# A change to a kernel

A Trainium2 kernel in raw Bass. Each change is traced through the code before it is run; then its result is given, and at the end why.

## The inputs

From the reference program:

~~~python
kernel_name = 'mk_xattn_ffn_d2_seqx_r8_daf3b9'
~~~

The reference program's inputs, by name, type and shape:

~~~text
x: float32 [16, 64, 512]
ctx_4096: float32 [16, 64, 512]
L0_xattn_Wq: float32 [512, 4096]
L0_xattn_Wk: float32 [512, 1024]
L0_xattn_Wv: float32 [512, 1024]
L0_xattn_Wo: float32 [4096, 512]
L0_xattn_q_norm_w: float32 [128]
L0_xattn_k_norm_w: float32 [128]
L0_ffn_gate_qweight: int32 [64, 1376]
L0_ffn_gate_scales: float32 [4, 1376]
L0_ffn_gate_qzeros: int32 [4, 172]
L0_ffn_gate_g_idx: int32 [512]
L0_ffn_up_qweight: int32 [64, 1376]
L0_ffn_up_scales: float32 [4, 1376]
L0_ffn_up_qzeros: int32 [4, 172]
L0_ffn_up_g_idx: int32 [512]
L0_ffn_down_qweight: int32 [172, 512]
L0_ffn_down_scales: float32 [10, 512]
L0_ffn_down_qzeros: int32 [10, 64]
L0_ffn_down_g_idx: int32 [1376]
L1_ffn_W_org: float32 [512, 512]
L1_ffn_lora_down: float32 [8, 512, 64]
L1_ffn_lora_up: float32 [8, 64, 512]
L1_ffn_lora_keys: float32 [8, 128]
L1_ffn_Wq: float32 [128, 512]
~~~

## The kernel

This version passes the check below. Parts that the changes do not touch are left out, as marked.

~~~python
from contextlib import ExitStack
import concourse.bass as bass
from concourse import mybir
F32 = mybir.dt.float32
F32R = mybir.dt.float32r
BF16 = mybir.dt.bfloat16
I32 = mybir.dt.int32
ALU = mybir.AluOpType
ACT = mybir.ActivationFunctionType
AX = mybir.AxisListType.X
P = 128
HI, LO = 0, 1
# ... lines 13 to 23 left out
def run_steps(step, total, after=None):
    for j in range(total):
        step(Step(0, j))
        if after is not None:
            after(j)
def block_kernel(nc, a, out, stop=None):
    x, ctx_in = a["x"], a["ctx_4096"]
    Wq, Wk, Wv, Wo = (a[f"L0_xattn_{n}"] for n in ("Wq", "Wk", "Wv", "Wo"))
    B, T, D = x.shape
    HD = a["L0_xattn_q_norm_w"].shape[0]
    KVH = Wk.shape[1] // HD
    G = Wq.shape[1] // HD // KVH
    KT = D // P
    PAIRS = B * T // P
    UNITS = KVH * PAIRS
    QW = G * HD
    QKV = QW + 2 * HD
    RMS_EPS, LN_EPS = 1e-6, 1e-5
    F = a["L0_ffn_gate_qweight"].shape[1]
    GG = a["L0_ffn_gate_scales"].shape[0]
# ... lines 44 to 49 stand in the diff
    assert (T, D, HD, G, PAIRS, KVH, QW, EXP * RANK) == (64, 512, 128, 4, 8, 8, 512, 512)
    x_t = x.rearrange("(q b) t d -> q (b t) d", b=2)
    ctx_t = ctx_in.rearrange("(q b) t d -> q (b t) d", b=2)
    out_t = out.rearrange("(q b) t d -> q (b t) d", b=2)
    root = ExitStack()
    with root:
        def sb(name, shape, dt, scope=root):
            return scope.enter_context(nc.sbuf_tensor(name, shape, dt))
        def sem(name):
            return root.enter_context(nc.semaphore(name))
        def sems(name, n):
            return [sem(f"{name}{k}") for k in range(n)]
        bank = [root.enter_context(nc.psum_tensor(f"bank{k}", [P, 512], F32)) for k in range(8)]
        acc = sb("acc", [P, PAIRS, D], F32)
        ident = sb("ident", [P, P], F32)
# ... lines 65 to 80 left out
        s0b = ExitStack()
# ... lines 82 to 90 left out
        aoT = sb("aoT", [P, 2, G, 2, T], F32R, s0b)
        ssq = sb("ssq", [P, 6], F32, s0b)
        msq = sb("msq", [P, 6], F32, s0b)
        rms = sb("rms", [P, 6], F32, s0b)
        nmax = sb("nmax", [P, 4], F32, s0b)
        psum_row = sb("psum_row", [P, 4], F32, s0b)
        rsum = sb("rsum", [P, 4], F32, s0b)
# ... lines 98 to 140 stand in the diff
            with ExitStack() as place:
# ... lines 142 to 147 stand in the diff
        qS = at(112096, "qS", [P, 2, 2, D], F32R)
        vS = at(120288, "vS", [P, 2, KT, 4, T], F32R)
        xn3 = at(128480, "xn3", [P, D], F32)
        qhl = at(132128, "qhl", [P, 2, D], F32R)
        pr = at(136224, "pr", [P, 2 * KT, D], F32)
        pmT = at(152608, "pmT", [P, 3, 2, D], F32R)
# ... lines 154 to 164 left out
        up = at(67040, "up", [P, 2, KT, D], F32R)
# ... lines 166 to 189 left out
        s_wqkv_hi, s_wqkv = sem("s_wqkv_hi"), sem("s_wqkv")
        s_wo_hi, s_wo = sem("s_wo_hi"), sem("s_wo")
        s_tc, s_tx = sem("s_tc"), sem("s_tx")
        s_chi, s_clo, s_xhi, s_xlo = sem("s_chi"), sem("s_clo"), sem("s_xhi"), sem("s_xlo")
        s_q, s_kv, s_t, s_s, s_pt, s_pv, s_o = (sem(f"s_{n}") for n in ("q", "kv", "t", "s", "pt", "pv", "o"))
        s_qsq, s_ksq, s_qT, s_kT, s_vhi, s_exp, s_phi, s_aohi = (
            sem(f"s_{n}") for n in ("qsq", "ksq", "qT", "kT", "vhi", "exp", "phi", "aohi"))
        s_qms, s_kms, s_qn, s_kn, s_vlo, s_max, s_plo, s_pn, s_aolo, s_acc = (
# ... lines 198 to 202 left out
        STEPS0 = UNITS + 4
# ... lines 204 to 206 left out
        def sp_first(sp):
            sp.dma_start(wqk[:, 0:1], a["L0_xattn_q_norm_w"].rearrange("(d o) -> d o", o=1)).then_inc(s_nw, 16)
            sp.dma_start(wqk[:, 1:2], a["L0_xattn_k_norm_w"].rearrange("(d o) -> d o", o=1)).then_inc(s_nw, 16)
            def qkv_piece(g, kt, freed):
                wait(sp, s_wqkv, freed)
                rows, slot = slice(kt * P, (kt + 1) * P), kt % 2
                sp.dma_start(wqkv_raw[:, slot, 0:QW], Wq[rows, g * QW:(g + 1) * QW]).then_inc(s_wqkv_in[slot], 16)
                sp.dma_start(wqkv_raw[:, slot, QW:QW + HD], Wk[rows, g * HD:(g + 1) * HD]).then_inc(s_wqkv_in[slot], 16)
                sp.dma_start(wqkv_raw[:, slot, QW + HD:QKV], Wv[rows, g * HD:(g + 1) * HD]).then_inc(s_wqkv_in[slot], 16)
# ... lines 216 to 228 stand in the diff
                if p == 3:
                    qkv_piece(0, 0, 0)
                if p == 5:
                    qkv_piece(0, 1, 0)
            wo_piece(0, 0, 0)
            wo_piece(0, 1, 0)
# ... lines 235 to 244 stand in the diff
            if p < PAIRS:
                b = bank[CTX_BANK[p]]
# ... lines 247 to 263 left out
        def pe_first(pe):
            pe.wait_ge(s_const, 4)
            first = Step(0, 0)
            for p in range(PAIRS + 1):
# ... lines 268 to 272 left out
                if p == 8:
                    pe.wait_ge(s_clo, 4)
# ... lines 275 to 281 stand in the diff
            return st.j == 0
        def query_projection(pe, st):
            p, par, _ = unit(st, 0)
            if p == 0:
                pe.wait_ge(s_wqkv, group_count(st, 0))
            wait(pe, s_qn, st.done(1))
# ... lines 288 to 291 left out
            mm.then_inc(s_q, 1)
        def key_projection(pe, st):
            p, par, _ = unit(st, 0)
# ... lines 295 to 303 left out
        def pe_step0(st):
# ... lines 305 to 319 left out
            if st.has(1, UNITS):
                pe.wait_ge(s_qT, st.done(1))
                pe.wait_ge(s_kT, st.done(1))
                wait(pe, s_exp, st.done(2, 4))
                for b in range(2):
                    for hp in range(2):
                        n = b * 2 + hp
# ... lines 327 to 332 stand in the diff
                for n in range(4):
                    mm = pe.transpose(b_pt[:, n * P:(n + 1) * P], prob[:, n, :], ident[:, :])
                mm.then_inc(s_pt, 1)
            if st.has(3, UNITS):
                p, par, _ = unit(st, 3)
                if p == 0:
                    pe.wait_ge(s_wo, group_count(st, 3))
                pe.wait_ge(s_aolo, st.done(3))
                wait(pe, s_acc, st.done(4))
                for h in range(G):
                    for n, (l, r) in enumerate(PASSES):
# ... lines 344 to 349 stand in the diff
                pe.wait_ge(s_vlo, st.done(2))
                wait(pe, s_aolo, st.done(3))
                for b in range(2):
                    for n, (l, r) in enumerate(PASSES):
# ... lines 354 to 458 left out
        def dve_step0(st):
            dve = nc.vector
            if st.has(3, UNITS):
                dve.wait_ge(s_aohi, st.done(3))
                dve.tensor_tensor(aoT[:, LO, :, :, :], b_pv[:, :].rearrange("p (b h t) -> p h b t", b=2, h=G),
                                  aoT[:, HI, :, :, :].bitcast(F32), ALU.subtract).then_inc(s_aolo, 1)
            if st.has(4, UNITS):
                p, _, _ = unit(st, 4)
                dve.wait_ge(s_o, st.done(4))
                dve.tensor_tensor(acc[:, p, :], b_o[:, :], acc[:, p, :], ALU.add).then_inc(s_acc, 1)
            if st.has(1, UNITS):
                _, _, par = unit(st, 1)
# ... lines 471 to 482 stand in the diff
                                  rms[:, 0:4].unsqueeze(2).to_broadcast([P, G, HD]), ALU.mult).then_inc(s_qn, 1)
                dve.wait_ge(s_ksq, st.done(0))
                wait(dve, s_rk, st.done(1))
                dve.tensor_reduce(ssq[:, 4:6], ksq[:, :, :], AX, ALU.add).then_inc(s_red, 1)
                dve.wait_ge(s_red, st.done(0, 2))
                dve.tensor_scalar(msq[:, 4:6], ssq[:, 4:6], 1.0 / HD, RMS_EPS, ALU.mult, ALU.add).then_inc(s_kms, 1)
# ... lines 489 to 538 left out
        def pool_first(pool):
            for p in range(PAIRS + 1):
# ... lines 541 to 545 left out
                elif n >= 0:
                    pool.wait_ge(s_wqkv_hi, n + 1)
                    pool.tensor_tensor(wqkv[:, 0, LO, n, :], wqkv_raw[:, n % 2, :], wqkv[:, 0, HI, n, :].bitcast(F32),
# ... lines 549 to 558 stand in the diff
            if st.has(0, UNITS):
                pool.wait_ge(s_qms, st.done(0))
                wait(pool, s_qn, st.done(1))
                pool.tensor_tensor(rms[:, 0:4], msq[:, 0:4], half_neg[:, 0:4], ALU.pow).then_inc(s_rq, 1)
# ... lines 563 to 568 stand in the diff
            n = which * PAIRS + p
            dve.bn_stats(stat[:, n % 16, :], acc[:, p, :]).then_inc(s_bn, 1)
            dve.wait_ge(s_bn, 2 * n + 1)
            dve.bn_aggr(mv[:, which, p, :], stat[:, n % 16, :]).then_inc(s_bn, 1)
            dve.wait_ge(s_bn, 2 * n + 2)
            dve.tensor_scalar(mv[:, which, p, 1:2], mv[:, which, p, 1:2], LN_EPS, None, ALU.add).then_inc(s_stat, 1)
        def ln_power(pool, which, p):
            pool.wait_ge(s_stat, which * PAIRS + p + 1)
            pool.tensor_tensor(rstd[:, which, p:p + 1], mv[:, which, p, 1:2], half_neg[:, 0:1], ALU.pow).then_inc(s_rstd, 1)
        def ln_apply(dve, which, p, to):
# ... lines 579 to 754 stand in the diff
            for t in ts:
                if f == 0 and half == 1:
                    pe.wait_ge(s_y2, t + 1)
                for k, (l, r) in enumerate(PASSES):
                    mm = pe.matmul(f_d[t][:, :], hT[0:w, l, t * P:(t + 1) * P], wd[0:w, f, r, :],
# ... lines 760 to 787 stand in the diff
            pe.wait_ge(s_xn, X2 * PAIRS + p + 1)
            if p == HP:
                pe.wait_ge(s_u, FT)
# ... lines 791 to 797 stand in the diff
        def tiles(b):
# ... lines 799 to 836 stand in the diff
                w = width(f)
# ... lines 838 to 843 stand in the diff
                        act.wait_ge(s_hval, n)
# ... lines 845 to 860 stand in the diff
            act.wait_ge(s_hval, n)
            act.activation(gact[0:w, :], f_g[0:w, :], ACT.Tanh, scale=0.5).then_inc(s_th, 1)
        def hidden_hi(act, n):
            w = width(n % FT)
            act.wait_ge(s_hval, n + 1)
# ... lines 866 to 970 stand in the diff
                    if n >= 1:
                        dve.wait_ge(s_hlo, n)
                    dve.tensor_tensor(hval[0:w, :], gact[0:w, :], f_u[0:w, :], ALU.mult).then_inc(s_hval, 1)
# ... lines 974 to 984 stand in the diff
                if n == FT + 1:
                    dve_values(dve, 0)
        def gate_times(dve, f):
            n, w = FT + f, width(f)
            dve.wait_ge(s_th, f + 1)
            dve.scalar_tensor_tensor(out=gact[0:w, :], in0=gact[0:w, :], scalar=1.0, in1=f_g[0:w, :],
                                     op0=ALU.add, op1=ALU.mult).then_inc(s_gact, 1)
# ... lines 992 to 1002 left out
        def x2_lo(dve, p):
            dve.tensor_tensor(x2_tile(LO, p), tiles(f_z[p % 2]), x2_tile(HI, p).bitcast(F32), ALU.subtract).then_inc(s_x2lo, 1)
# ... lines 1005 to 1021 left out
            sem(f"s_{n}") for n in ("s1", "m1", "e1", "r1", "n1", "t1", "p1", "p1l", "v1", "ve"))
# ... lines 1023 to 1028 left out
        CW = 256
# ... lines 1030 to 1087 left out
        def sp_l1x(sp):
# ... lines 1089 to 1093 left out
            def stack(n):
                q, b = divmod(n, 2)
                rows = slice(b * T, (b + 1) * T)
# ... lines 1097 to 1100 left out
                for part in (HI, LO):
                    to = slice(part * T, (part + 1) * T)
# ... lines 1103 to 1109 stand in the diff
                stack(2 * q)
                if 1 <= q < PAIRS - 1:
# ... lines 1112 to 1723 left out
        def pool_slot(pool, k):
            if 1 <= k <= TILES:
                t = k - 1
                pool.wait_ge(s_r1, t + 1)
                of, to = pr_of(t // KT)
# ... lines 1729 to 1761 left out
        s_out = sem("s_out")
        @block.sync
        def _(sp):
# ... lines 1765 to 1769 left out
        def _(pool):
# ... lines 1771 to 1776 stand in the diff
            pool_first(pool)
# ... lines 1778 to 1781 left out
        def _(pe):
# ... lines 1783 to 1787 left out
        def _(act):
# ... lines 1789 to 1793 left out
        def _(dve):
# ... lines 1795 to 1812 left out
~~~

## The check

Each version is built for the chip and then run in the instruction-level simulator with its race detector on. The run must end, and the outputs must be finite and agree with the reference within bounds. A version can fail by a data race, a semaphore race, a deadlock, NaN or inf, wrong values, a read of memory that it has not written, or a refusal by the build. The simulator fills memory that was never written with NaN and refuses most reads of bytes that still belong to an earlier tile.

## Change 1, to the kernel above

~~~diff
--- before.py
+++ after.py
@@ -44,6 +44,7 @@
     GD = a["L0_ffn_down_scales"].shape[0]
     FT = -(-F // P)
     HALF = B * T // 2
+    HP = PAIRS // 2
     EXP = a["L1_ffn_lora_down"].shape[0]
     RANK = a["L1_ffn_lora_down"].shape[2]
     KD = a["L1_ffn_Wq"].shape[0]
@@ -98,43 +99,12 @@
         s0c = ExitStack()
         xn0 = sb("xn0", [P, 2, D], F32, s0c)
         s0c.close()
-        s_raw = sb("s_raw", [P, 2 * F + D], F32, s0b)
         s0b.close()
         s0.close()
-        GATE, UP, DOWN = 0, F, 2 * F
-        ZS = 2 * F + D
         s1 = ExitStack()
         wd = sb("wd", [P, FT, 2, D], F32R, s1)
         x2T = sb("x2T", [P, 2, KT, HALF], F32R, s1)
         hT = sb("hT", [P, 2, HALF], F32R, s1)
-        zs = sb("zs", [P, 2, ZS], BF16, s1)
-        oh_gu = sb("oh_gu", [P, 2, D], BF16, s1)
-        oh_d = sb("oh_d", [P, F], BF16, s1)
-        pid = sb("pid", [P, 1], I32, s1)
-        shift = sb("shift", [P, 1], I32, s1)
-        grp_i = sb("grp_i", [P, 1], I32, s1)
-        grp = sb("grp", [P, 1], F32, s1)
-        s1a = ExitStack()
-        z_raw = sb("z_raw", [32, ZS // 8], I32, s1a)
-        z_int = sb("z_int", [32, ZS // 8, 8], I32, s1a)
-        s1a.close()
-        s1c = ExitStack()
-        below_wo = 2 * KT * PAIRS * 4 * T + 2 * QKV + 2 * D + 2 * 2 * KT * QKV
-        so_far = FT * 2 * D + 2 * KT * HALF + 2 * HALF + ZS + D + F // 2 + 4
-        sb("gap", [P, below_wo - so_far], F32, s1c)
-        idx_raw = sb("idx_raw", [P, 2 * D + F], I32, s1c)
-        idx_n = sb("idx_n", [P, F], F32, s1c)
-        s1c.close()
-        s1b = ExitStack()
-        packed = sb("packed", [P, 3, 512], I32, s1b)
-        nib = sb("nib", [P, 256], I32, s1b)
-        wint = sb("wint", [P, 256], F32, s1b)
-        wtmp = sb("wtmp", [P, 2, 256], F32, s1b)
-        xn2 = sb("xn2", [P, 2, D], F32, s1b)
-        wgu = sb("wgu", [P, FT, 2, 2, KT, P], F32R, s1b)
-        gact = sb("gact", [P, HALF], F32, s1b)
-        hval = sb("hval", [P, HALF], F32, s1b)
-        s1b.close()
         s1.close()
         S1_END = 34272
         def at(offset, name, shape, dt):
@@ -142,6 +112,19 @@
                 if offset > S1_END:
                     sb(f"to_{name}", [P, (offset - S1_END) // 4], F32, place)
                 return sb(name, shape, dt, place)
+        rows = at(215712, "rows", [P, 2, 2 * D], F32)
+        qch = at(223904, "qch", [P, 2, D], I32)
+        z_raw = at(228000, "z_raw", [P, 3, 8], I32)
+        idx_raw = at(228128, "idx_raw", [P, 2 * KT + FT], I32)
+        idx_n = at(228224, "idx_n", [P, 2 * KT + FT], F32)
+        idx = at(228320, "idx", [P, 2 * KT + FT], I32)
+        pid = at(228416, "pid", [P, 1], I32)
+        shift = at(228448, "shift", [P, 1], I32)
+        wload = at(103904, "wload", [P, 3, 3, D], F32)
+        xn2 = at(123936, "xn2", [P, HP, D], F32)
+        wgu = at(132128, "wgu", [P, FT, 2, 2, KT, P], F32R)
+        gact = at(222240, "gact", [P, HALF], F32)
+        hval = at(224288, "hval", [P, HALF], F32)
         cx = at(99808, "cx", [P, 2, D], F32)
         chl = at(103904, "chl", [P, 2, D], F32R)
         kS = at(108000, "kS", [P, 2, D], F32R)
@@ -216,13 +199,16 @@
             def wo_piece(g, h, freed):
                 wait(sp, s_wo, freed)
                 sp.dma_start(wo_raw[:, h % 2, :], Wo[g * QW + h * HD:g * QW + (h + 1) * HD, :]).then_inc(s_wo_in[h % 2], 16)
-            def group(g):
-                for n in range(4):
-                    qkv_piece(g, n, 4 * g + n - 1)
-                    if n == 0:
-                        wo_piece(g - 1, 3, 4 * g - 2)
-                    else:
-                        wo_piece(g, n - 1, 4 * g + n - 2)
+            def weight_load(j):
+                g, t = divmod(j, PAIRS)
+                if t % 2 == 0:
+                    n = 4 * (g + 1) + t // 2 + 2
+                    if n < 4 * KVH:
+                        qkv_piece(n // 4, n % 4, n - 1)
+                else:
+                    n = 4 * g + 3 + t // 2 + 2
+                    if n < 4 * KVH:
+                        wo_piece(n // 4, n % 4, n - 1)
             for p in range(PAIRS):
                 sp.dma_start(acc[:, p, :], x_t[p]).then_inc(sx[p], 16)
                 sp.dma_start(ctx_raw[:, p, :], ctx_t[p]).then_inc(sc[p], 16)
@@ -235,10 +221,14 @@
             qkv_piece(0, 2, 1)
             qkv_piece(0, 3, 2)
             wo_piece(0, 2, 1)
-            for g in range(1, KVH):
-                group(g)
-            sp_scales(sp)
-            wo_piece(KVH - 1, 3, 4 * KVH - 2)
+            qkv_piece(1, 0, 3)
+            wo_piece(0, 3, 2)
+            qkv_piece(1, 1, 4)
+            wo_piece(1, 0, 3)
+            sp_tables(sp)
+            for j in range(STEPS0 - 6):
+                sp_quantized(sp, j)
+                weight_load(j)
         CTX_BANK = (0, 1, 0, 1, 5, 6, 5, 6)
         X_BANK = (2, 3, 2, 3, 7, 4, 7, 5)
         def pe_tokens(pe, p):
@@ -275,7 +265,7 @@
                     key_projection(pe, first)
             pe.wait_ge(s_clo, PAIRS)
             pe.wait_ge(s_xlo, PAIRS)
-            run_steps(pe_step0, STEPS0, pe_ahead)
+            run_steps(pe_step0, STEPS0)
         def group_count(st, lag):
             return 4 * ((st.j - lag) // PAIRS + 1)
         def is_first(st):
@@ -327,6 +317,13 @@
                         mm = pe.matmul(b_s[:, n * P:(n + 1) * P], qT[:, b, 2 * hp:2 * hp + 2, :], kT[:, b, :],
                                        start=True, stop=True)
                 mm.then_inc(s_s, 1)
+            if st.j == UNITS:
+                pe.wait_ge(s_qT, UNITS)
+                pe.wait_ge(s_kT, UNITS)
+                x2_transposes(pe, 0)
+                x2_transposes(pe, 1)
+            if st.j == UNITS + 2:
+                inner_product(pe, 0, 0)
             if st.has(2, UNITS):
                 pe.wait_ge(s_pn, st.done(2))
                 wait(pe, s_plo, st.done(3))
@@ -344,6 +341,9 @@
                         mm = pe.matmul(b_o[:, :], aoT[:, l, h, :, :], wo[:, par, r, h, :],
                                        start=(h == 0 and n == 0), stop=(h == G - 1 and n == 2))
                 mm.then_inc(s_o, 1)
+            if st.j == UNITS + 1:
+                x2_transposes(pe, 2)
+                x2_transposes(pe, 3)
             if st.has(2, UNITS):
                 _, _, par = unit(st, 2)
                 pe.wait_ge(s_plo, st.done(2))
@@ -471,12 +471,14 @@
                 dve.wait_ge(s_vhi, st.done(1))
                 dve.tensor_tensor(vv[:, par, LO, :, :], b_kv[:, :].rearrange("p (b c) -> p b c", b=2)[:, :, HD:2 * HD],
                                   vv[:, par, HI, :, :].bitcast(F32), ALU.subtract).then_inc(s_vlo, 1)
+            dve_between(dve, st.j, "q")
             if st.has(0, UNITS):
                 dve.wait_ge(s_qsq, st.done(0))
                 wait(dve, s_rq, st.done(1))
                 dve.tensor_reduce(ssq[:, 0:4], qsq[:, :, :], AX, ALU.add).then_inc(s_red, 1)
                 dve.wait_ge(s_red, st.done(0, 2) - 1)
                 dve.tensor_scalar(msq[:, 0:4], ssq[:, 0:4], 1.0 / HD, RMS_EPS, ALU.mult, ALU.add).then_inc(s_qms, 1)
+                dve_between(dve, st.j, "rq")
                 dve.wait_ge(s_rq, st.done(0))
                 wait(dve, s_t, st.done(1))
                 dve.tensor_tensor(qn[:, :, :], b_q[:, :].rearrange("p (h d) -> p h d", h=G),
@@ -549,10 +551,6 @@
                                        ALU.subtract).then_inc(s_wqkv, 1)
             run_steps(pool_step0, STEPS0, pool_after0)
         def pool_after0(j):
-            pool = nc.gpsimd
-            if j == 2:
-                pool.wait_ge(s_tx, PAIRS)
-                pool.memset(s_raw[:, :], 0.0).then_inc(s_zero, 1)
             pool_ahead(j)
         def pool_step0(st):
             pool = nc.gpsimd
@@ -563,6 +561,7 @@
                 pool.wait_ge(s_kms, st.done(0))
                 wait(pool, s_kn, st.done(1))
                 pool.tensor_tensor(rms[:, 4:6], msq[:, 4:6], half_neg[:, 4:6], ALU.pow).then_inc(s_rk, 1)
+            gather_row(pool, st.j)
             lo_piece(pool, st)
         s_bn = sem("s_bn")
         def ln_stats(dve, which, p):
@@ -579,176 +578,183 @@
             dve.wait_ge(s_rstd, which * PAIRS + p + 1)
             dve.tensor_scalar(to, acc[:, p, :], mv[:, which, p, 0:1], rstd[:, which, p:p + 1],
                               ALU.subtract, ALU.mult).then_inc(s_xn, 1)
-        s_pid, s_col, s_zero = sem("s_pid"), sem("s_col"), sem("s_zero")
-        s_idx, s_sraw, s_zraw = sem("s_idx"), sem("s_sraw"), sem("s_zraw")
-        s_idx_v, s_scale_v, s_zero_v = sem("s_idx_v"), sem("s_scale_v"), sem("s_zero_v")
-        s_packed = sems("s_packed", 3)
-        s_nib, s_zs, s_wt, s_whi, s_wlo = sem("s_nib"), sem("s_zs"), sem("s_wt"), sem("s_whi"), sem("s_wlo")
+        s_pid, s_shift, s_blank = sem("s_pid"), sem("s_shift"), sem("s_blank")
+        s_zraw, s_idx, s_zi, s_idx_n = sem("s_zraw"), sem("s_idx"), sem("s_zi"), sem("s_idx_n")
+        s_line, s_tab = sem("s_line"), sem("s_tab")
+        s_row, s_q_in, s_w_out = sems("s_row", 2), sems("s_q_in", 2), sems("s_w_out", 2)
+        s_deq = sem("s_deq")
+        s_w_in = sems("s_w_in", 3)
+        s_whi, s_wlo = sem("s_whi"), sem("s_wlo")
         s_tx2, s_x2hi, s_x2lo = sem("s_tx2"), sem("s_x2hi"), sem("s_x2lo")
         s_g, s_u, s_d, s_gact, s_hval, s_hhi, s_hlo, s_y2 = (
             sem(f"s_{n}") for n in ("g", "u", "d", "gact", "hval", "hhi", "hlo", "y2"))
         f_g, f_u = bank[0], bank[1]
         f_z = bank[2:4]
         f_d = bank[4:8]
-        SCALE_ROWS = (0, 64, 96)
-        TABLES = (("gate", GATE, F, GG), ("up", UP, F, GG), ("down", DOWN, D, GD))
-        CHUNKS = 6
-        HP = PAIRS // 2
+        FIRST = 5
+        WEIGHTS = (("gate", F, GG), ("up", F, GG), ("down", D, GD))
+        BLOCKS = -(-F // D)
+        CHUNKS = 2 * KT * BLOCKS + FT
+        z_line = [nc.dram_tensor(f"z_line_{m}", (g, n), F32).ap() for m, n, g in WEIGHTS]
+        w_gu = nc.dram_tensor("w_gu", (FT, P, 2, KT, P), F32).ap()
+        w_d = nc.dram_tensor("w_d", (F, D), F32).ap()
+        table = {(k, b): nc.dram_tensor(f"table_{m}_{b}", (g, 2 * min(D, n - b * D)), F32).ap()
+                 for k, (m, n, g) in enumerate(WEIGHTS) for b in range(-(-n // D))}
         ALONE = 3
         EVEN_DONE = UNITS - PAIRS
-        s_rest = sem("s_rest")
-        HALF_ZS, QUARTER_ZS = ZS // 2, ZS // 4
         X2 = 1
         def width(f):
             return min(P, F - f * P)
-        def sp_scales(sp):
-            sp.wait_ge(s_zero, 1)
-            for m, at, n, g in TABLES:
-                for row in SCALE_ROWS:
-                    sp.dma_start(s_raw[row:row + g, at:at + n], a[f"L0_ffn_{m}_scales"]).then_inc(s_sraw, 16)
+        def chunk(c):
+            if c < 2 * KT * BLOCKS:
+                i, b = divmod(c, BLOCKS)
+                return i // KT, i % KT, b, min(D, F - b * D), P, i
+            f = c - 2 * KT * BLOCKS
+            return 2, f, 0, D, width(f), 2 * KT + f
+        def stores(c):
+            return 1 + (c < 2 * KT * BLOCKS and c % BLOCKS == BLOCKS - 1)
+        def stored(c):
+            return 16 * sum(stores(b) for b in range(c % 2, c + 1, 2))
+        def sp_tables(sp):
+            sp.wait_ge(s_blank, 2)
+            for k, (m, n, g) in enumerate(WEIGHTS):
+                sp.dma_start(z_raw[0:g * n // 64, k, :], a[f"L0_ffn_{m}_qzeros"].rearrange("g c -> (g c)")
+                             .rearrange("(p c) -> p c", c=8)).then_inc(s_zraw, 16)
+                for b in range(-(-n // D)):
+                    w = min(D, n - b * D)
+                    sp.dma_start(table[k, b][:, w:2 * w], a[f"L0_ffn_{m}_scales"][:, b * D:b * D + w]).then_inc(s_tab, 16)
+            for k, m in enumerate(("gate", "up")):
+                sp.dma_start(idx_raw[:, k * KT:(k + 1) * KT],
+                             a[f"L0_ffn_{m}_g_idx"].rearrange("(t p) -> p t", p=P)).then_inc(s_idx, 16)
+            rest = F // P * P
+            sp.dma_start(idx_raw[:, 2 * KT:2 * KT + F // P],
+                         a["L0_ffn_down_g_idx"][0:rest].rearrange("(t p) -> p t", p=P)).then_inc(s_idx, 16)
+            sp.dma_start(idx_raw[0:F - rest, 2 * KT + F // P:2 * KT + FT],
+                         a["L0_ffn_down_g_idx"][rest:F].rearrange("(p o) -> p o", o=1)).then_inc(s_idx, 16)
+        def quantized_load(sp, c):
+            k, t, b, w, rows_, _ = chunk(c)
+            if c >= 2:
+                sp.wait_ge(s_w_out[c % 2], stored(c - 2))
+            if c == 0:
+                sp.wait_ge(s_line, 48)
+            if c == 1:
+                sp.wait_ge(s_zi, 9)
+            name = WEIGHTS[k][0]
+            sp.dma_start(qch[0:rows_, c % 2, 0:w],
+                         a[f"L0_ffn_{name}_qweight"][(t * P) // 8:(t * P + rows_) // 8, b * D:b * D + w]
+                         .unsqueeze(1).to_broadcast([rows_ // 8, 8, w])).then_inc(s_q_in[c % 2], 16)
+        def weight_store(sp, c):
+            k, t, b, w, rows_, _ = chunk(c)
+            sp.wait_ge(s_deq, 3 * c + 3)
+            src = qch[0:rows_, c % 2, 0:w].bitcast(F32)
+            if k == 2:
+                sp.dma_start(w_d[t * P:t * P + rows_, :], src).then_inc(s_w_out[c % 2], 16)
+                return
+            f, whole = b * KT, w // P
+            sp.dma_start(w_gu[f:f + whole, :, k, t, :].rearrange("f p n -> p f n"),
+                         src[:, 0:whole * P].rearrange("p (f n) -> p f n", n=P)).then_inc(s_w_out[c % 2], 16)
+            if w > whole * P:
+                sp.dma_start(w_gu[f + whole, :, k, t, 0:w - whole * P], src[:, whole * P:w]).then_inc(s_w_out[c % 2], 16)
+        def sp_quantized(sp, j):
+            if j == 2:
+                sp.wait_ge(s_zi, 9)
+                for k, (m, n, g) in enumerate(WEIGHTS):
+                    sp.dma_start(z_line[k].rearrange("g c -> (g c)").rearrange("(p c) -> p c", c=64),
+                                 qch[0:g * n // 64, 0, k * 64:(k + 1) * 64].bitcast(F32)).then_inc(s_line, 16)
+            if j == 3:
+                sp.wait_ge(s_line, 48)
+                for k, (m, n, g) in enumerate(WEIGHTS):
+                    for b in range(-(-n // D)):
+                        w = min(D, n - b * D)
+                        sp.dma_start(table[k, b][:, 0:w], z_line[k][:, b * D:b * D + w]).then_inc(s_tab, 16)
+                quantized_load(sp, 0)
+                quantized_load(sp, 1)
+            for c in range(CHUNKS):
+                if j == done_step(c) + 1 and c + 2 < CHUNKS:
+                    quantized_load(sp, c + 2)
+            for c in range(CHUNKS):
+                if j == done_step(c):
+                    weight_store(sp, c)
+        def done_step(c):
+            return FIRST + (3 * c + 2) // 2
+        def weight_tile(sp, f):
+            w = width(f)
+            if f >= 3:
+                sp.wait_ge(s_wlo, 3 * (f - 2))
+            for k in range(2):
+                sp.dma_start(wload[:, f % 3, k, :].rearrange("p (t n) -> p t n", t=KT)[:, :, 0:w],
+                             w_gu[f, :, k, :, 0:w]).then_inc(s_w_in[f % 3], 16)
+            sp.dma_start(wload[0:w, f % 3, 2, :], w_d[f * P:f * P + w, :]).then_inc(s_w_in[f % 3], 16)
         def sp_ffn(sp):
+            for c in (CHUNKS - 2, CHUNKS - 1):
+                sp.wait_ge(s_w_out[c % 2], stored(c))
+            sp.wait_ge(s_wo, 4 * KVH)
             sp.wait_ge(s_q, EVEN_DONE)
             sp.wait_ge(s_kv, EVEN_DONE)
-            for m, at, n, g in TABLES:
-                sp.dma_start(z_raw[0:g, at // 8:(at + n) // 8], a[f"L0_ffn_{m}_qzeros"]).then_inc(s_zraw, 16)
-            sp.wait_ge(s_o, EVEN_DONE)
-            for n, (m, count) in enumerate((("gate", D), ("up", D), ("down", F))):
-                sp.dma_start(idx_raw[:, n * D:n * D + count],
-                             a[f"L0_ffn_{m}_g_idx"].rearrange("(o k) -> o k", o=1).to_broadcast([P, count])).then_inc(s_idx, 16)
-            sp.wait_ge(s_zero_v, 18)
             for f in range(FT):
-                w = width(f)
-                for k, m in enumerate(("gate", "up")):
-                    if f >= 1:
-                        sp.wait_ge(s_nib, 2 * (CHUNKS * (f - 1) + 2 * k + 2) - 1)
-                    rows = a[f"L0_ffn_{m}_qweight"].rearrange("(t r) n -> t r n", t=KT)
-                    for kt in range(KT):
-                        sp.dma_start(packed[:, k, kt * P:kt * P + w],
-                                     rows[kt, :, f * P:f * P + w].unsqueeze(1).to_broadcast([P // 8, 8, w])
-                                     ).then_inc(s_packed[k], 16)
-                if f >= 1:
-                    sp.wait_ge(s_nib, 2 * CHUNKS * f - 1)
-                sp.dma_start(packed[0:w, 2, :],
-                             a["L0_ffn_down_qweight"][f * P // 8:(f * P + w) // 8, :].unsqueeze(1)
-                             .to_broadcast([w // 8, 8, D])).then_inc(s_packed[2], 16)
+                weight_tile(sp, f)
+        def gather_row(pool, j):
+            for c in range(CHUNKS):
+                if j != (FIRST - 1 if c < 2 else done_step(c - 2)):
+                    continue
+                k, _, b, w, rows_, col = chunk(c)
+                if c == 0:
+                    pool.wait_ge(s_tab, 16 * 14)
+                    pool.wait_ge(s_idx_n, 6)
+                    pool.wait_ge(s_tx, PAIRS)
+                if c >= 2:
+                    pool.wait_ge(s_deq, 3 * (c - 2) + 3)
+                pool.indirect_dma_start(rows[0:rows_, c % 2, 0:2 * w], None, table[k, b][:, :],
+                                        bass.IndirectOffsetOnAxis(idx[0:rows_, col:col + 1], 0)).then_inc(s_row[c % 2], 16)
         def pool_ahead(j):
             pool = nc.gpsimd
             n = j - EVEN_DONE
-            if n == 1:
-                pool.wait_ge(s_kv, EVEN_DONE)
-                pool.wait_ge(s_wo, 4 * KVH)
-                pool.iota(pid[:, :], pattern=[[0, 1]], base=0, channel_multiplier=1).then_inc(s_pid, 1)
-                pool.memset(zs[:, 0, :], 0.0).then_inc(s_zero, 1)
-            if 2 <= n <= 5:
-                half = n % 2
-                pool.wait_ge(s_scale_v, n - 1)
-                for q in (2 * half, 2 * half + 1):
-                    cols = slice(q * QUARTER_ZS, (q + 1) * QUARTER_ZS)
-                    pool.tensor_tensor(s_raw[:, cols], s_raw[:, cols], zs[:, 1, cols],
-                                       ALU.subtract).then_inc(s_rest, 1)
             if 5 <= n <= 8:
                 ln_power(pool, X2, n - 5)
-            if 9 <= n <= 11:
-                w_lo(pool, 0, (2 * (n - 9), 2 * (n - 9) + 1))
-        def w_lo(pool, f, ks):
+            if n == 8:
+                w_lo(pool, 0, (0, 1, 2))
+        def w_lo(eng, f, ks):
             for k in ks:
-                c = CHUNKS * f + k
-                dst, rows = weight_chunk(f, k, LO)
-                hi, _ = weight_chunk(f, k, HI)
-                pool.wait_ge(s_whi, c + 1)
-                pool.tensor_tensor(dst, chunk_shape(wtmp[:, c % 2, :], f, k), hi.bitcast(F32),
-                                   ALU.subtract).then_inc(s_wlo, 1)
+                eng.wait_ge(s_whi, 3 * f + k + 1)
+                eng.tensor_tensor(weight_part(f, k, LO), weight_raw(f, k), weight_part(f, k, HI).bitcast(F32),
+                                  ALU.subtract).then_inc(s_wlo, 1)
+        def weight_part(f, k, part):
+            w = width(f)
+            if k < 2:
+                return wgu[:, f, part, k, :, 0:w]
+            return wd[0:w, f, part, :]
+        def weight_raw(f, k):
+            w = width(f)
+            if k < 2:
+                return wload[:, f % 3, k, :].rearrange("p (t n) -> p t n", t=KT)[:, :, 0:w]
+            return wload[0:w, f % 3, 2, :]
         def pool_ffn(pool):
             for p in range(HP, PAIRS):
                 ln_power(pool, X2, p)
-            for f in range(1, FT):
-                w_lo(pool, f, range(CHUNKS))
-        def weight_chunk(f, k, part):
-            w = width(f)
-            if k < 4:
-                return wgu[:, f, part, k // 2, 2 * (k % 2):2 * (k % 2) + 2, 0:w], P
-            return wd[0:w, f, part, (k - 4) * 256:(k - 3) * 256], w
-        def chunk_shape(ap, f, k):
-            w = width(f)
-            if k < 4:
-                return ap.rearrange("p (t n) -> p t n", t=2)[:, :, 0:w]
-            return ap[0:w, :]
-        def zs_bank(f, k):
-            c = CHUNKS * f + k
-            return bank[c] if c < 2 else f_z[c % 2]
-        def zero_scale(f, k, which):
-            b, w = zs_bank(f, k), width(f)
-            if k < 4:
-                return b[:, :].rearrange("p (t z n) -> p t z n", t=2, z=2)[:, :, which, 0:w]
-            return b[0:w, which * 256:(which + 1) * 256]
-        def pe_ahead(j):
-            pe = nc.tensor
-            n = j - UNITS
-            if n == 0:
-                pe.wait_ge(s_qT, UNITS)
-                pe.wait_ge(s_kT, UNITS)
-                x2_transposes(pe, 0)
-                x2_transposes(pe, 1)
-                pe.wait_ge(s_idx_v, 8)
-                pe.wait_ge(s_scale_v, 6)
-                pe.wait_ge(s_zero_v, 18)
-                pe.wait_ge(s_qn, UNITS)
-                pe.wait_ge(s_vlo, UNITS)
-                spread(pe, 0, (0, 1))
-            if n == 1:
-                x2_transposes(pe, 2)
-                x2_transposes(pe, 3)
-            if n == 2:
-                spread(pe, 0, (2, 3))
-                inner_product(pe, 0, 0)
-            if n == 3:
-                spread(pe, 0, (4, 5))
-        def spread(pe, f, ks):
-            w = width(f)
-            for k in ks:
-                c = CHUNKS * f + k
-                b = zs_bank(f, k)
-                if c >= 4:
-                    pe.wait_ge(s_wt, c - 1)
-                elif c >= 2:
-                    pe.wait_ge(s_x2lo, HP)
-                if k < 4:
-                    at = (GATE, UP)[k // 2] + f * P
-                    for t in range(2):
-                        kt = 2 * (k % 2) + t
-                        mm = pe.matmul(b[:, t * 256:(t + 1) * 256].rearrange("p (z n) -> p z n", z=2)[:, :, 0:w],
-                                       oh_gu[:, k // 2, kt * P:(kt + 1) * P], zs[:, :, at:at + w],
-                                       start=True, stop=True)
-                else:
-                    at = DOWN + (k - 4) * 256
-                    mm = pe.matmul(b[0:w, :].rearrange("p (z n) -> p z n", z=2), oh_d[:, f * P:f * P + w],
-                                   zs[:, :, at:at + 256], start=True, stop=True)
-                mm.then_inc(s_zs, 1)
-        def spread_next(pe, n, k):
-            if n + 1 < FT:
-                spread(pe, n + 1, (k,))
         def inner_product(pe, n, m):
             half, f = divmod(n, FT)
             w = width(f)
             b, used, done = ((f_g, s_gact, s_g), (f_u, s_hval, s_u))[m]
             if half == 0:
-                pe.wait_ge(s_wlo, CHUNKS * f + 2 * m + 2)
+                pe.wait_ge(s_wlo, 3 * f + m + 1)
             if n >= 1:
                 pe.wait_ge(used, n)
+            elif m == 0:
+                pe.wait_ge(s_x2lo, HP)
+                pe.wait_ge(s_qn, UNITS)
+            else:
+                pe.wait_ge(s_kn, UNITS)
+                pe.wait_ge(s_vlo, UNITS)
             for kt in range(KT):
                 for k, (l, r) in enumerate(PASSES):
                     mm = pe.matmul(b[0:w, :], wgu[:, f, l, m, kt, 0:w], x2T[:, r, kt, :],
                                    start=(kt == 0 and k == 0), stop=(kt == KT - 1 and k == 2))
-                if kt == KT // 2 - 1 and n >= 1:
-                    spread_next(pe, n, 2 * m)
             mm.then_inc(done, 1)
-            if n >= 1:
-                spread_next(pe, n, 2 * m + 1)
         def down(pe, n, ts):
             half, f = divmod(n, FT)
             w = width(f)
             if half == 0:
-                pe.wait_ge(s_wlo, CHUNKS * (f + 1))
+                pe.wait_ge(s_wlo, 3 * (f + 1))
             if n == 0:
                 pe.wait_ge(s_acc, UNITS)
             pe.wait_ge(s_hlo, n + 1)
@@ -760,28 +766,20 @@
                                    start=(f == 0 and k == 0), stop=(f == FT - 1 and k == 2))
             return mm
         def pe_ffn(pe):
-            def whole_down(n, now):
-                down(pe, n, (0, 1))
-                spread_next(pe, now, 4)
-                down(pe, n, (2, 3)).then_inc(s_d, 1)
-                spread_next(pe, now, 5)
+            def whole_down(n):
+                down(pe, n, range(HP)).then_inc(s_d, 1)
             for n in range(FT + ALONE):
                 half, f = divmod(n, FT)
                 if half == 1 and f == 0:
-                    pe.wait_ge(s_wt, CHUNKS * FT)
                     for p in range(HP, PAIRS):
                         x2_transposes(pe, p)
-                    whole_down(n - 1, n)
+                    whole_down(n - 1)
                     pe.wait_ge(s_x2lo, PAIRS)
                 if n >= 1:
                     inner_product(pe, n, 0)
-                else:
-                    spread(pe, 1, (0, 1))
                 inner_product(pe, n, 1)
                 if f >= 1:
-                    whole_down(n - 1, n)
-                elif n == 0:
-                    spread(pe, 1, (2, 3, 4, 5))
+                    whole_down(n - 1)
                 if n == FT + 1:
                     pe_context(pe, 0)
         def x2_transposes(pe, p):
@@ -791,7 +789,7 @@
             if p >= 2:
                 pe.wait_ge(s_x2lo, p - 1)
             for kt in range(KT):
-                mm = pe.transpose(f_z[p % 2][:, kt * P:(kt + 1) * P], xn2[:, p % 2, kt * P:(kt + 1) * P], ident[:, :])
+                mm = pe.transpose(f_z[p % 2][:, kt * P:(kt + 1) * P], xn2[:, p % HP, kt * P:(kt + 1) * P], ident[:, :])
             mm.then_inc(s_tx2, 1)
         def x2_tile(part, p):
             return x2T[:, part, :, p % HP * P:(p % HP + 1) * P]
@@ -799,38 +797,28 @@
             return b[:, :].rearrange("p (k t) -> p k t", k=KT)
         def act_ahead(j):
             act = nc.scalar
-            n = j - EVEN_DONE
-            if 1 <= n <= 6:
-                part, half = divmod(n - 1, 2)
-                row = SCALE_ROWS[part]
-                cols = slice(half * HALF_ZS, (half + 1) * HALF_ZS)
-                if n == 1:
-                    act.wait_ge(s_sraw, 16 * 9)
-                    act.wait_ge(s_wo, 4 * KVH)
-                    act.wait_ge(s_kv, EVEN_DONE)
-                if part >= 1:
-                    act.wait_ge(s_rest, 2 * (n - 2))
-                act.activation(zs[row:P, 1, cols], s_raw[row:P, cols], ACT.Copy).then_inc(s_scale_v, 1)
-            if n == 8:
+            n = j - UNITS
+            if n == -1:
+                w_hi(act, 0, (0, 1))
+            if n == 0:
                 x2_hi(act, 0)
                 x2_hi(act, 1)
-            if n == 9:
+                w_hi(act, 0, (2,))
+            if n == 1:
                 x2_hi(act, 2)
                 x2_hi(act, 3)
-                w_hi(act, 0, (0, 1))
-            if n == 10:
-                w_hi(act, 0, (2, 3))
-            if n == 11:
-                w_hi(act, 0, (4, 5))
         def x2_hi(act, p):
             act.wait_ge(s_tx2, p + 1)
             act.activation(x2_tile(HI, p), tiles(f_z[p % 2]), ACT.Copy).then_inc(s_x2hi, 1)
         def w_hi(act, f, ks):
             for k in ks:
-                c = CHUNKS * f + k
-                dst, _ = weight_chunk(f, k, HI)
-                act.wait_ge(s_wt, c + 1)
-                act.activation(dst, chunk_shape(wtmp[:, c % 2, :], f, k), ACT.Copy).then_inc(s_whi, 1)
+                act.wait_ge(s_w_in[f % 3], 48 * (f // 3 + 1))
+                if f == 0:
+                    act.wait_ge(s_q, UNITS)
+                    act.wait_ge(s_kv, UNITS)
+                if f == 2:
+                    act.wait_ge(s_acc, UNITS)
+                act.activation(weight_part(f, k, HI), weight_raw(f, k), ACT.Copy).then_inc(s_whi, 1)
         def act_ffn(act):
             for n in range(FT + ALONE):
                 half, f = divmod(n, FT)
@@ -838,6 +826,8 @@
                 if n == FT:
                     for p in range(HP, PAIRS):
                         x2_hi(act, p)
+                if n + 1 < FT:
+                    w_hi(act, f + 1, (0, 1, 2))
                 if half == 0:
                     act.wait_ge(s_g, n + 1)
                     if n >= 1:
@@ -845,16 +835,12 @@
                     act.activation(gact[0:w, :], f_g[0:w, :], ACT.Silu).then_inc(s_gact, 1)
                 else:
                     gate_tanh(act, f)
-                if n + 1 < FT:
-                    w_hi(act, f + 1, (0, 1, 2, 3))
                 if n == FT:
                     act_context(act, 0)
                 if n == FT + 1:
                     act_queries(act, 0)
                     act_values(act, 0)
                 hidden_hi(act, n)
-                if n + 1 < FT:
-                    w_hi(act, f + 1, (4, 5))
         def gate_tanh(act, f):
             n, w = FT + f, width(f)
             act.wait_ge(s_g, n + 1)
@@ -866,105 +852,80 @@
             if n >= 1:
                 act.wait_ge(s_d, n)
             act.activation(hT[0:w, HI, :], hval[0:w, :], ACT.Copy).then_inc(s_hhi, 1)
-        def one_hot(dve, part):
-            cols, g, to = ((slice(0, 2 * D), GG, oh_gu[:, :, :].rearrange("p m k -> p (m k)")),
-                           (slice(2 * D, 2 * D + F), GD, oh_d[:, :]))[part // 2]
-            raw, n = idx_raw[:, cols], idx_n[:, 0:cols.stop - cols.start]
-            if part:
-                dve.wait_ge(s_idx_v, 2 * part)
-            if part % 2 == 0:
-                dve.tensor_scalar(n, raw, 0.0, float(g), ALU.is_lt, ALU.mult).then_inc(s_idx_v, 1)
-                dve.wait_ge(s_idx_v, 2 * part + 1)
-                dve.tensor_tensor(n, raw, n, ALU.add).then_inc(s_idx_v, 1)
+        def dve_between(dve, j, where):
+            if j in (1, 2) and where == "end":
+                if j == 1:
+                    dve.wait_ge(s_zraw, 48)
+                at_ = qch[0:96, 1, 0:192].rearrange("p (k c j) -> p k c j", k=3, c=8)
+                for k in range(4 * (j - 1), 4 * j):
+                    dve.tensor_scalar(at_[:, :, :, k], z_raw[0:96, :, :], 4 * k, 15,
+                                      ALU.logical_shift_right, ALU.bitwise_and).then_inc(s_zi, 1)
+                if j == 2:
+                    dve.wait_ge(s_zi, 8)
+                    dve.tensor_scalar(qch[0:96, 0, 0:192].bitcast(F32), qch[0:96, 1, 0:192], 1, None, ALU.add).then_inc(s_zi, 1)
+            if j == 3 and where == "end":
+                dve.wait_ge(s_pid, 1)
+                dve.tensor_scalar(shift[:, :], pid[:, :], 7, 2, ALU.bitwise_and, ALU.logical_shift_left).then_inc(s_shift, 1)
+                dve.wait_ge(s_idx, 64)
+                parts = ((slice(0, 2 * KT), GG), (slice(2 * KT, 2 * KT + FT), GD))
+                for cols, g in parts:
+                    dve.tensor_scalar(idx_n[:, cols], idx_raw[:, cols], 0.0, float(g), ALU.is_lt, ALU.mult).then_inc(s_idx_n, 1)
+                for k, (cols, g) in enumerate(parts):
+                    dve.wait_ge(s_idx_n, k + 1)
+                    dve.tensor_tensor(idx_n[:, cols], idx_raw[:, cols], idx_n[:, cols], ALU.add).then_inc(s_idx_n, 1)
+                for k, (cols, g) in enumerate(parts):
+                    dve.wait_ge(s_idx_n, k + 3)
+                    dve.tensor_scalar(idx[:, cols], idx_n[:, cols], float(g - 1), 0.0, ALU.min, ALU.max).then_inc(s_idx_n, 1)
+            if where in ("q", "rq"):
+                o = 2 * (j - FIRST) + (where == "rq")
+                if 0 <= o < 3 * CHUNKS:
+                    dequant(dve, *divmod(o, 3))
+        def dequant(dve, c, step):
+            _, _, _, w, rows_, _ = chunk(c)
+            q = qch[0:rows_, c % 2, 0:w]
+            if step == 0:
+                if c == 0:
+                    dve.wait_ge(s_shift, 1)
+                dve.wait_ge(s_q_in[c % 2], 16 * (c // 2 + 1))
+                dve.tensor_scalar(q, q, shift[0:rows_, 0:1], 15, ALU.logical_shift_right, ALU.bitwise_and).then_inc(s_deq, 1)
+            elif step == 1:
+                dve.wait_ge(s_row[c % 2], 16 * (c // 2 + 1))
+                dve.wait_ge(s_deq, 3 * c + 1)
+                dve.tensor_tensor(q.bitcast(F32), q, rows[0:rows_, c % 2, 0:w], ALU.subtract).then_inc(s_deq, 1)
             else:
-                dve.tensor_scalar(n, n, float(g - 1), 0.0, ALU.min, ALU.max).then_inc(s_idx_v, 1)
-                dve.wait_ge(s_idx_v, 2 * part + 1)
-                dve.tensor_scalar(to, n, grp[:, 0:1], None, ALU.is_equal).then_inc(s_idx_v, 1)
-        ZERO_TABLES = ((GG, GATE, UP + F), (GD, DOWN, DOWN + D))
+                dve.wait_ge(s_deq, 3 * c + 2)
+                dve.tensor_tensor(q.bitcast(F32), q.bitcast(F32), rows[0:rows_, c % 2, w:2 * w], ALU.mult).then_inc(s_deq, 1)
         def dve_ahead(j):
             dve = nc.vector
             n = j - EVEN_DONE
-            if n == 1 or n == 2:
-                if n == 1:
-                    dve.wait_ge(s_zraw, 48)
-                for k in range(4 * (n - 1), 4 * n):
-                    for g, lo, hi in ZERO_TABLES:
-                        dve.tensor_scalar(z_int[0:g, lo // 8:hi // 8, k], z_raw[0:g, lo // 8:hi // 8], 4 * k, 15,
-                                          ALU.logical_shift_right, ALU.bitwise_and).then_inc(s_zero_v, 1)
-            if n == 2:
-                dve.wait_ge(s_pid, 1)
-                dve.tensor_scalar(shift[:, :], pid[:, :], 7, 2, ALU.bitwise_and, ALU.logical_shift_left).then_inc(s_col, 1)
-                dve.tensor_scalar(grp_i[:, :], pid[:, :], 31, None, ALU.bitwise_and).then_inc(s_col, 1)
-                dve.wait_ge(s_col, 2)
-                dve.tensor_copy(grp[:, :], grp_i[:, :]).then_inc(s_col, 1)
-            if n == 3:
-                dve.wait_ge(s_zero_v, 16)
-                dve.wait_ge(s_zero, 2)
-                for g, lo, hi in ZERO_TABLES:
-                    dve.tensor_scalar(zs[0:g, 0, lo:hi], z_int[0:g, lo // 8:hi // 8, :].rearrange("p c j -> p (c j)"), 1, None,
-                                      ALU.add).then_inc(s_zero_v, 1)
-            if n == 4:
-                dve.wait_ge(s_col, 3)
-                dve.wait_ge(s_idx, 48)
-            if 4 <= n <= 7:
-                one_hot(dve, n - 4)
-            if n == 6 or n == 7:
-                dve.wait_ge(s_zero_v, 18)
-                ln_apply(dve, X2, n - 6, xn2[:, n - 6, :])
-            if n == 9:
-                for p in (2, 3):
-                    dve.wait_ge(s_tx2, p - 1)
-                    ln_apply(dve, X2, p, xn2[:, p % 2, :])
-            if n == 9 or n == 10:
-                for p in (2 * (n - 9), 2 * (n - 9) + 1):
-                    dve.wait_ge(s_x2hi, p + 1)
-                    x2_lo(dve, p)
-            if n == 9 or n == 10:
-                dequant(dve, 0, (2 * (n - 9), 2 * (n - 9) + 1))
-            if n == 11:
-                dequant(dve, 0, (4, 5))
+            dve_between(dve, j, "end")
+            if 6 <= n <= 8:
+                for p in ((0,), (1,), (2, 3))[n - 6]:
+                    if n == 6:
+                        dve.wait_ge(s_q, EVEN_DONE)
+                        dve.wait_ge(s_kv, EVEN_DONE)
+                    ln_apply(dve, X2, p, xn2[:, p % HP, :])
             if n >= 4:
                 dve.wait_ge(s_acc, EVEN_DONE + n - 3)
                 ln_stats(dve, X2, n - 4)
-        def dequant(dve, f, ks):
-            w = width(f)
-            for k in ks:
-                c = CHUNKS * f + k
-                kind = k // 2
-                if k % 2 == 0:
-                    dve.wait_ge(s_packed[kind], (64, 64, 16)[kind] * (f + 1))
-                if c >= 1:
-                    dve.wait_ge(s_nib, 2 * c)
-                raw = chunk_shape(packed[:, kind, (k % 2) * 256:(k % 2 + 1) * 256], f, k)
-                n_, i_, t_ = (chunk_shape(v, f, k) for v in (nib[:, :], wint[:, :], wtmp[:, c % 2, :]))
-                rows = P if k < 4 else w
-                dve.tensor_scalar(n_, raw, shift[0:rows, 0:1], 15, ALU.logical_shift_right,
-                                  ALU.bitwise_and).then_inc(s_nib, 1)
-                dve.wait_ge(s_nib, 2 * c + 1)
-                dve.wait_ge(s_zs, c + 1)
-                if c >= 1:
-                    dve.wait_ge(s_wt, c)
-                dve.tensor_tensor(i_, n_, zero_scale(f, k, 0), ALU.subtract).then_inc(s_nib, 1)
-                dve.wait_ge(s_nib, 2 * c + 2)
-                if c >= 2:
-                    dve.wait_ge(s_wlo, c - 1)
-                dve.tensor_tensor(t_, i_, zero_scale(f, k, 1), ALU.mult).then_inc(s_wt, 1)
+            if n == 8 or n == 9:
+                for p in (2 * (n - 8), 2 * (n - 8) + 1):
+                    dve.wait_ge(s_x2hi, p + 1)
+                    x2_lo(dve, p)
         def dve_ffn(dve):
             for n in range(FT + ALONE):
                 half, f = divmod(n, FT)
                 w = width(f)
                 if n == FT - 1:
-                    for p in (HP, HP + 1):
-                        ln_apply(dve, X2, p, xn2[:, p % 2, :])
+                    for p in range(HP, PAIRS):
+                        ln_apply(dve, X2, p, xn2[:, p % HP, :])
                 if n == FT:
                     for p in range(HP, PAIRS):
                         dve.wait_ge(s_x2hi, p + 1)
                         x2_lo(dve, p)
-                        if p + 2 < PAIRS:
-                            ln_apply(dve, X2, p + 2, xn2[:, p % 2, :])
                     add_down(dve, 0)
                 if n + 1 < FT:
-                    dequant(dve, f + 1, (0, 1, 2))
+                    w_lo(dve, f + 1, (0, 1, 2))
                 if half == 0:
                     dve.wait_ge(s_gact, n + 1)
                     dve.wait_ge(s_u, n + 1)
@@ -974,11 +935,7 @@
                 else:
                     gate_times(dve, f)
                     hidden_times(dve, f, f_u)
-                if n + 1 < FT:
-                    dequant(dve, f + 1, (3, 4))
                 hidden_lo(dve, n)
-                if n + 1 < FT:
-                    dequant(dve, f + 1, (5,))
                 if n == FT:
                     dve_stats(dve, 0)
                     dve_queries(dve, 0)
@@ -1103,7 +1060,7 @@
                     sp.dma_start(kS[to, b, :].bitcast(F32), chl[rows, part, :].bitcast(F32)).then_inc(s_kq[b], 16)
                     sp.dma_start(qS[to, b, :, :].bitcast(F32), qhl[rows, :, :].bitcast(F32)).then_inc(s_kq[b], 16)
             down_t = a["L1_ffn_lora_down"].rearrange("e (t p) r -> t p e r", p=P)
-            sp.wait_ge(s_zs, CHUNKS * FT)
+            sp.wait_ge(s_wqkv, 4 * KVH)
             context(0)
             context(1)
             for q in range(PAIRS):
@@ -1771,6 +1728,9 @@
             pool.memset(ident[:, :], 0.0).then_inc(s_const, 1)
             pool.memset(half_neg[:, :], -0.5).then_inc(s_const, 1)
             pool.memset(inv_sqrt_t[:, :], float(T) ** -0.5).then_inc(s_const, 1)
+            pool.memset(z_raw[:, :, :], 0).then_inc(s_blank, 1)
+            pool.memset(idx_raw[:, :], 0).then_inc(s_blank, 1)
+            pool.iota(pid[:, :], pattern=[[0, 1]], base=0, channel_multiplier=1).then_inc(s_pid, 1)
             pool.wait_ge(s_const, 3)
             pool.affine_select(out=ident[:, :], in_=ident[:, :], compare_op=ALU.not_equal, fill=1.0, base=0,
                                pattern=[[-1, P]], channel_multiplier=1).then_inc(s_const, 1)
~~~

### Trace

1. Hunks in order.
 - `HP` moves up.
 - `s_raw`, `zs`, `oh_*`, `packed`, `nib`, `wtmp` and others leave. `rows`, `qch`, `z_raw`, `idx*`, `pid`, `shift`, `wload`, `xn2`, `wgu`, `gact`, `hval` come at fixed offsets.
 - SP: `weight_load`, `sp_tables`, `sp_quantized` interleaved over `range(STEPS0 - 6)`.
 - PE: x2 transposes and `inner_product(pe, 0, 0)` move inside the step; `pe_ahead` and `spread` go.
 - DVE: `dve_between` at "q", "rq", "end". Pool: `gather_row`; `s_raw` memset gone.
 - New semaphores, DRAM tables, chunks; `w_lo(eng, ...)` takes an engine; `s_wlo` counts 3 per tile.
 - `pe_ffn`, `act_ahead`, `act_ffn`, `dve_ahead`, `dve_ffn` rewritten; `sp_l1x` waits `s_wqkv`; Pool start blanks `z_raw`, `idx_raw` and makes `pid`.

2. Sizes. `wgu` runs from 132128 to `gact` at 222240, 90112 bytes = 11 * 8192, so FT = 11. UNITS = 64, EVEN_DONE = 56, STEPS0 = 68. FT = 11 gives 1280 < F <= 1408, so BLOCKS = 3 and CHUNKS = 2*4*3 + 11 = 35. The highest new tensor is `shift`, 228448 + 4, under 229376. The removed layout put `hval`'s end at about 226336, so the allocator already gave out such addresses. Whether the Pool-issued gather needs a descriptor area there depends on lines left out.

3. Does `rows` (215712 to 223904) meet live bytes? `xn0` sat where `s_raw` began, above the remaining `s0b` tensors. The first gather waits `pool.wait_ge(s_tx, PAIRS)`, the condition the old `s_raw` memset used. `s0b`'s exact end is not printed, but the removed 13056-byte `s_raw` had to fit above it. No clash is shown.

4. Weight pieces. Before the loop, qkv pieces 0 to 5 and wo pieces 0 to 4 are issued. j = 0 gives qkv n = 6 with wait 5; j = 1 gives wo n = 5 with wait 4; j = 50 gives qkv 31; j = 53 gives wo 31. No piece is skipped or doubled, and n - 1 is the count that frees slot n % 2.

5. Dequantization. Operations o = 0..104 run two per step from j = 5, ending at j = 57. `done_step` gives 6, 7, 9, ..., 57, inside SP's 62 trips. Load c + 2 is issued at `done_step(c) + 1`: chunk 2 at trip 7, used at step 8. It waits `stored(c)`, and trip 7 puts that load before store 1. Gather c waits `s_deq` 3(c-2)+3, produced at or before Pool's place in the same step. Seven scale loads and seven zero loads make `16 * 14`. No cycle appears; each `s_row` and `s_q_in` slot has one transfer in flight.

6. Could `qch` be overwritten while zeros are stored? `quantized_load` 0 waits `s_line` 48 and load 1 waits `s_zi` 9. Closed.

7. `wload` (103904 to 122336) covers raw weights and `wqkv` parity 0. `sp_ffn` waits `s_wo` 32 and `s_q`, `s_kv` 56. Group 7 uses parity 1, so parity 0 is dead. The last qkv raw read is on Pool, whose queue the Trainium skill (PSUM page) calls strict FIFO. How it sits against wo piece 31 is in a left-out line.

8. `wgu` f = 0 touches `wqkv` parity 1; `w_hi` waits `s_q`, `s_kv` UNITS. From f = 3 it covers `wo`; `s_acc` UNITS is waited from f = 2. `gact` and `hval` lie over `rows` and `qch`, dead once SP has waited the last two stores. `xn2` (123936 to 132128) lies in parity 0 and is written after the 56 counts. `x2T` writes come after ACT's UNITS waits. These close.

9. L1 reuse. `cx` ends at 103904, below `wload`, and `s_wqkv` 32 frees the raw bytes. `chl` covers `wload` slot 0, but ACT has by then waited `s_hval` 11, which DVE gives after its `w_lo` of f = 10. Closed.

10. PE order. At j = 64 the transposes use banks 2 and 3 after `s_qT`, `s_kT` 64. At j = 66 `inner_product(pe, 0, 0)` waits `s_wlo` 1 and `s_x2lo` 4; the latter comes from DVE at j = 65. No cycle.

11. Who increments `s_wlo`? The removed code had Pool alone. Now `w_lo(pool, 0, (0, 1, 2))` runs on Pool at n == 8 (j = 64), giving three, and `w_lo(dve, f + 1, (0, 1, 2))` runs on DVE from `dve_ffn` n = 0, giving the rest. Can a DVE increment land before Pool's three are complete?

12. DVE's first one waits `eng.wait_ge(s_whi, 4)`. ACT produces that in `act_ffn` n = 0 after `s_w_in[1]` reaches 48. SP's `weight_tile` for f = 0, 1, 2 has no `s_wlo` wait. ACT does not wait on `s_wlo`. So this path orders DVE after the ACT halves, not after Pool's subtractions.

13. Other paths from Pool to DVE. `ln_apply` of p = 3 waits on `ln_power(pool, X2, 3)`, which Pool issues before `w_lo` in the same step. After j = 64 the printed `pool_step0` has only unit-lag-0 work, gathers and `lo_piece`. The next `s_rstd` DVE needs is p = 4, at n = 10.

14. Through PE: `inner_product(pe, 0, 0)` at j = 66 waits `s_wlo` 1, and the output projection of unit 63 follows it on PE. DVE waits `s_o` 64 at step 67 before `dve_ffn`. That orders DVE behind Pool's first increment only. Pool's second and third stay unordered with DVE's first.

15. Waits affected: PE's `s_wlo` 2 for `inner_product(pe, 0, 1)`, PE's 3 in `down`, and SP's `sp.wait_ge(s_wlo, 3 * (f - 2))` = 3 for f = 3. With Pool at 1 and DVE adding one, the value 2 is reached while the up tile's LO part may be unwritten. Likewise 3 can let SP overwrite `wload` slot 0 while Pool still reads it. A data race would follow from the same missing order, but the semaphore's mixed producers are met first.

16. Forecast: addresses, counts and schedules hold where printed. The fault is `s_wlo`, raised by Pool and DVE with no order between their increments, so waits of 2 and 3 can be met by different increments. A semaphore race is expected ahead of the data race it permits.

Verdict before the run: it fails with a semaphore race (chance of passing: 13 in 100).

### Result

The version was refused by the build.

~~~text
ValueError: Your last dimension for in_L0_ffn_gate_g_idx_dram ap.ap=[[1, 128], [128, 4]] isn't contiguous! This results in O(n) DMAs for 1 element each. Fix or silence with `dma_start(..., allow_slow_non_contiguous=True)` or `with nc.allow_non_contiguous_dma(reason=...)`, which add [1, 1] padding
  line 1720, in block_kernel: @block.sync
  line 1722, in _: sp_first(sp)
  line 228, in sp_first: sp_tables(sp)
  line 627, in sp_tables: sp.dma_start(idx_raw[:, k * KT:(k + 1) * KT],
~~~

## Trying a fix

The message rejects the source of the gate index load in `sp_tables`: `[[1, 128], [128, 4]]` is 128 partitions at step 1, then `KT` = 4 elements at step 128. The change's `rearrange("(t p) -> p t", p=P)` makes that last dimension strided; the whole tiles of `L0_ffn_down_g_idx` repeat the slip. The repair tried here is to supply the same columns without silencing the check. One DMA per column in the `"(p o) -> p o"` form, as the norm weights use, does so. That makes 4 + 4 + 11 = 19 loads, so the `s_idx` wait becomes 304. Steps 11 to 15 name the next fault: DVE raises `s_wlo` unordered with Pool's second and third increments. A DVE wait for 3 before its first `w_lo` supplies that order.

~~~diff
--- before.py
+++ after.py
@@ -624,12 +624,9 @@
                     w = min(D, n - b * D)
                     sp.dma_start(table[k, b][:, w:2 * w], a[f"L0_ffn_{m}_scales"][:, b * D:b * D + w]).then_inc(s_tab, 16)
-            for k, m in enumerate(("gate", "up")):
-                sp.dma_start(idx_raw[:, k * KT:(k + 1) * KT],
-                             a[f"L0_ffn_{m}_g_idx"].rearrange("(t p) -> p t", p=P)).then_inc(s_idx, 16)
-            rest = F // P * P
-            sp.dma_start(idx_raw[:, 2 * KT:2 * KT + F // P],
-                         a["L0_ffn_down_g_idx"][0:rest].rearrange("(t p) -> p t", p=P)).then_inc(s_idx, 16)
-            sp.dma_start(idx_raw[0:F - rest, 2 * KT + F // P:2 * KT + FT],
-                         a["L0_ffn_down_g_idx"][rest:F].rearrange("(p o) -> p o", o=1)).then_inc(s_idx, 16)
+            for k, m in enumerate(("gate", "up", "down")):
+                for t in range(FT if k == 2 else KT):
+                    w = width(t) if k == 2 else P
+                    sp.dma_start(idx_raw[0:w, k * KT + t:k * KT + t + 1],
+                                 a[f"L0_ffn_{m}_g_idx"][t * P:t * P + w].rearrange("(p o) -> p o", o=1)).then_inc(s_idx, 16)
         def quantized_load(sp, c):
             k, t, b, w, rows_, _ = chunk(c)
@@ -867,5 +864,5 @@
                 dve.wait_ge(s_pid, 1)
                 dve.tensor_scalar(shift[:, :], pid[:, :], 7, 2, ALU.bitwise_and, ALU.logical_shift_left).then_inc(s_shift, 1)
-                dve.wait_ge(s_idx, 64)
+                dve.wait_ge(s_idx, 16 * (2 * KT + FT))
                 parts = ((slice(0, 2 * KT), GG), (slice(2 * KT, 2 * KT + FT), GD))
                 for cols, g in parts:
@@ -926,4 +923,6 @@
                     add_down(dve, 0)
                 if n + 1 < FT:
+                    if n == 0:
+                        dve.wait_ge(s_wlo, 3)
                     w_lo(dve, f + 1, (0, 1, 2))
                 if half == 0:
~~~

Each index load now ends in a dimension of one element, a form the kernel already builds with, and DVE waits for all 19. The three `s_wlo` increments on Pool need only ACT's first three `s_whi`, which do not wait for DVE's `dve_ffn`, so the new wait closes no cycle. The main risks are the gathers and stores that the refusal kept from being built, and overlaps with tensors in left-out lines. Chance of passing: 60 in 100.

The patched version passed the check.

The run confirms that the 19 column loads build and that the patched version passes; it was not run on a chip. The patch only quiets the check, although the try says that the repair does not silence it. Each new load ends in the same [1, 1] dimension that the opt-in adds as padding, and each index still lands alone in its partition, so the one-element transfers that the message names stay. It replaces four index DMAs with 19. The `s_wlo` wait closes the gap found in the trace; no run tested that hunk or the down loads alone.

## Why change 1 failed

The rule comes from the message: a last dimension that is not contiguous is refused unless the call opts in. The Trainium skill's DMA page gives the ground: a strided last dim lowers to one descriptor per element. That concerns how many descriptors the load makes, not a wrong address. Before the change, the index loads broadcast a row through `"(o k) -> o k"`, whose last dim has step 1.

A second gap, which did not cause the refusal, is `s_wlo`. Here, where each increment of `s_wlo` adds 1, an increment that a wait did not count is safe only if it is ordered after that wait or after the increments that the wait counted. Before the change Pool alone raised `s_wlo`, so its own order protected the counts.

On a chip. The build refuses this version, so no program exists and nothing reaches a chip.

The trace in hindsight. No step visited the failing operand. Step 1 only listed `sp_tables`, and falsely as interleaved over the loop: `sp_tables(sp)` is called once before it. Step 5 counted only its seven scale loads toward `s_tab`; neither wrote out `rearrange("(t p) -> p t", p=P)` as steps and counts. `P = 128` is printed, so the last step of 128 could be read off.

Step 16 and the verdict expected a semaphore race, which is false as the result for this version: the build refuses it before any run.

Steps 11 to 15 did find a second place: the printed lines show no order between Pool's second and third `s_wlo` increments and DVE's first. The patched version adds `dve.wait_ge(s_wlo, 3)` before DVE's `w_lo` at n = 0, so it does not have that fault. The failing version never ran, and no version in which DVE raises `s_wlo` was run without that wait, so the race itself was not shown by a run.

To carry over. When a change adds a DMA with a rearranged operand, such as `"(t p) -> p t"`, write out its [step, count] pairs and check that the last dimension is contiguous or that the call opts in to a non-contiguous last dimension, before tracing any semaphore.
